# A change to a kernel

A Trainium2 kernel in raw Bass. Each change is traced through the code before it is run; then its result is given, and at the end why.

## The inputs

From the reference program:

~~~python
kernel_name = 'mk_xattn_ffn_d2_seqx_r8_1c0767'
~~~

The reference program's inputs, by name, type and shape:

~~~text
x: float32 [4, 256, 256]
ctx_512: float32 [4, 256, 64]
mask_SxS2_bk1: bool [256, 256]
mask_BxS2_bf0: bool [4, 256]
L0_xattn_W_k: float32 [64, 64]
L0_xattn_b_k: float32 [64]
L0_xattn_ln_gamma: float32 [256]
L0_xattn_ln_beta: float32 [256]
L0_ffn_gate_w: float32 [256, 8]
L0_ffn_w1: float32 [8, 256, 1024]
L0_ffn_b1: float32 [8, 1024]
L0_ffn_w2: float32 [8, 1024, 256]
L0_ffn_b2: float32 [8, 256]
L0_ffn_wd: float32 [8, 256, 32]
L0_ffn_wu: float32 [8, 32, 256]
L0_ffn_sw1: float32 [256, 1024]
L0_ffn_sb1: float32 [1024]
L0_ffn_sw2: float32 [1024, 256]
L0_ffn_sb2: float32 [256]
L0_ffn_swd: float32 [256, 32]
L0_ffn_swu: float32 [32, 256]
L1_xattn_Wq: float32 [64, 64]
L1_xattn_bq: float32 [64]
L1_xattn_Wk: float32 [64, 64]
L1_xattn_bk: float32 [64]
L1_ffn_lut: float32 [16]
L1_ffn_gate_idx: int32 [688, 256]
L1_ffn_up_idx: int32 [688, 256]
L1_ffn_down_idx: int32 [256, 688]
~~~

## The kernel

This version passes the check below. Parts that the changes do not touch are left out, as marked.

~~~python
from contextlib import ExitStack
import concourse.bass as bass
from concourse import mybir
F32 = mybir.dt.float32
F32R = mybir.dt.float32r
BF16 = mybir.dt.bfloat16
I32 = mybir.dt.int32
U32 = mybir.dt.uint32
U8 = mybir.dt.uint8
ALU = mybir.AluOpType
ACT = mybir.ActivationFunctionType
AX = mybir.AxisListType
P = 128
B, S, D = 4, 256, 256
NTOK = B * S
T = NTOK // P
HT = T // 2
DK = D // P
H = 64
E, TOPK, RANK = 8, 2, 32
HID = 1024
CAP = int(NTOK * 1.25 / E)
SLOTS = TOPK * CAP
NF = HID // P
STEPS = NF + 1
UNITS = E + 2
UTOK = NTOK // 2
AHEAD = 6
LAG = 2
RING = 3
INTER, LUTN = 688, 16
NG = -(-INTER // P)
LASTG = INTER - (NG - 1) * P
GATE0, UP0, DOWN0 = 0, DK * INTER, 2 * DK * INTER
LUTW = DOWN0 + NG * D
JOBS = E
JW = LUTW // JOBS
JOPS = 21
# ... lines 39 to 45 stand in the diff
    xbuf = t["xbuf"]
    ctx = ExitStack()
    with ctx:
        def sb(name, shape, dt=F32):
            return ctx.enter_context(nc.sbuf_tensor(name, shape, dt))
        def sem(name):
            return ctx.enter_context(nc.semaphore(name))
        ident = sb("ident", [P, P])
        before = sb("before", [P, P], BF16)
# ... lines 55 to 57 left out
        minus_half = sb("minus_half", [P, 2])
        round_of = sb("round_of", [P, 3, TOPK])
        ctxT = sb("ctxT", [H + 1, NTOK])
        projw = sb("projw", [H + 1, 3, H])
        gamma = sb("gamma", [P, S])
        beta = sb("beta", [P, S])
        gate_w = sb("gate_w", [P, DK, E])
        gate_parts = sb("gate_parts", [P, DK, P], F32R)
        logitsT = sb("logitsT", [2 * E, NTOK])
        logits = sb("logits", [P, T, E])
        b1 = sb("b1", [P, E + 1, NF])
        lut = sb("lut", [P, LUTN])
        x = sb("x", [P, T, D])
        xn = sb("xn", [P, T, ROW])
        scores = sb("scores", [P, T, S])
        mask_u8 = sb("mask_u8", [P, 2, S], U8)
        pad_u8 = sb("pad_u8", [P, B, S], U8)
        mask_add = sb("mask_add", [P, T, S], BF16)
        xT_hi = sb("xT_hi", [P, 2, DK, UTOK], F32R)
        xT_lo = sb("xT_lo", [P, 2, DK, UTOK], F32R)
# ... lines 78 to 84 left out
        h32 = sb("h32", [P, 2 * NF * SLOTS])
        h_hi = sb("h_hi", [P, RING, S], F32R)
        h_lo = sb("h_lo", [P, RING, S], F32R)
        lowrank = sb("lowrank", [P, UTOK])
# ... lines 89 to 95 left out
        gw_lo = sb("gw_lo", [P, LUTW], F32R)
        kT = sb("kT", [H, NTOK])
        outT = sb("outT", [H, 2, S])
        sm = sb("sm", [P, 2, 2, S])
        bst = sb("bst", [P, T, 6])
        mv = sb("mv", [P, 5, T, 2])
        vare = sb("vare", [P, 5, T])
# ... lines 103 to 109 stand in the diff
        top8 = sb("top8", [P, T, E])
        topi = sb("topi", [P, T, E], U32)
        topf = sb("topf", [P, T, TOPK])
        onehot = sb("onehot", [P, T, TOPK, E], BF16)
        ldiff = sb("ldiff", [P, T, E + TOPK])
        lexp = sb("lexp", [P, T, E + TOPK])
        lrs = sb("lrs", [P, T])
        poh = sb("poh", [P, T, TOPK, E])
        pos = sb("pos", [P, T, TOPK])
        base = sb("base", [P, T, TOPK])
        over = sb("over", [P, T, TOPK])
        third_at = sb("third_at", [P, 1])
        slot_i = sb("slot_i", [P, 2, 3], U32)
        put_f = sb("put_f", [P, T, TOPK])
# ... lines 124 to 129 stand in the diff
        hb = [ctx.enter_context(nc.psum_tensor(f"hb{i}", [P, 512], F32)) for i in range(RING)]
        yb = [ctx.enter_context(nc.psum_tensor(f"yb{i}", [P, 512], F32)) for i in range(2)]
        tb = [ctx.enter_context(nc.psum_tensor(f"tb{i}", [P, 512], F32)) for i in range(2)]
        rb = ctx.enter_context(nc.psum_tensor("rb", [P, 512], F32))
        down_banks = (rb, yb[0])
        lt_banks = (rb, tb[0])
        ct_banks = (rb, tb[1])
        sc_banks = (yb[0], yb[1], tb[0], tb[0])
        parts = [bank[:, 0:HT * 2 * E].rearrange("p (t a e) -> p t a e", a=2, e=E) for bank in ct_banks]
        counts = [bank[:, P:P + HT * TOPK * E] for bank in ct_banks]
        x3n_ok = sem("x3n_ok")
        x_in = [sem(f"x_in{b}") for b in range(B)]
        ctx_in = sem("ctx_in")
        ln_in = sem("ln_in")
# ... lines 144 to 151 left out
        xbuf_zero = sem("xbuf_zero")
        scattered = sem("scattered")
        y_out = [sem(f"y_out{q}") for q in range(2)]
        x_kept = sem("x_kept")
        x_back = [sem(f"x_back{b}") for b in range(B)]
        out_done = sem("out_done")
# ... lines 158 to 171 stand in the diff
        outT_mm = sem("outT_mm")
        outT_sb = sem("outT_sb")
        sim_mm = sem("sim_mm")
        sm_step = sem("sm_step")
        nmx_ok = sem("nmx_ok")
        exp_ok = sem("exp_ok")
        xn_ok = sem("xn_ok")
# ... lines 179 to 182 left out
        gate_ok = sem("gate_ok")
# ... lines 184 to 199 left out
        w_hi_ok = sem("w_hi_ok")
        w_lo_ok = sem("w_lo_ok")
        mm1 = sem("mm1")
        h32_ok = sem("h32_ok")
        mm2 = sem("mm2")
        third_mm = sem("third_mm")
# ... lines 206 to 214 stand in the diff
        gu_mm = sem("gu_mm")
        silu_ok = sem("silu_ok")
        prod_ok = sem("prod_ok")
        g_lo_ok = sem("g_lo_ok")
        down_mm = sem("down_mm")
        x4_ok = sem("x4_ok")
# ... lines 221 to 223 left out
        def blocks_of(shared):
            return UTOK // P if shared else SLOTS // P
        def hidden(s, shared, turn):
            if shared:
                at = turn * NF * SLOTS + s % RING * UTOK
                return h32[:, at:at + UTOK]
            at = (turn * NF + s) * SLOTS
            return h32[:, at:at + SLOTS]
        def product(r):
            return h32[:, r * 2 * S:r * 2 * S + S]
        def gate_of(r):
            return h32[:, r * 2 * S + S:(r + 1) * 2 * S]
        def u_is(u, n):
            return isinstance(u, int) and u == n
        def exp_rows(which, b):
            if b < 2:
                return sm[:, b, :, :]
            if which == 0:
                return scores[:, 2 * b:2 * b + 2, :]
            return xg[:, b - 2, 0:2, 0:S]
        def columns_of(shared):
            return UTOK if shared else SLOTS
        @block.sync
        def _(sp):
            for b in range(B):
                sp.dma_start(x[:, 2 * b:2 * b + 2, :],
                             t["x"][b].rearrange("(i p) d -> p i d", p=P)).then_inc(x_in[b], 16)
                if b == 0:
                    sp.dma_start(ctxT[:, :], t["ctxT"]).then_inc(ctx_in, 16)
                    sp.dma_start(projw[:, :, :], t["projw"]).then_inc(ctx_in, 16)
            sp.dma_start(gamma[:, :], t["gamma"]).then_inc(ln_in, 16)
            sp.dma_start(beta[:, :], t["beta"]).then_inc(ln_in, 16)
            sp.dma_start(gate_w[:, :, :], t["gate_w"].rearrange("(k p) e -> p k e", p=P)).then_inc(gate_in, 16)
# ... lines 257 to 264 left out
            sp.wait_ge(zero_ok, 2)
            for e in range(E):
                sp.dma_start(xbuf[e, :, :].rearrange("(a p) d -> p a d", a=4), blank).then_inc(xbuf_zero, 16)
# ... lines 268 to 282 left out
            def load_rows(u, turn, reused=True):
                rows = t["xbuf"][u - 1, :, :]
                sp.wait_ge(scattered, 16 * T * TOPK)
                if u_is(u, 1):
                    sp.wait_ge(sc_mm, B)
# ... lines 288 to 291 left out
                sp.dma_start(xg[0:H, turn, 2, :], rows[2 * P:SLOTS, :]).then_inc(xg_in[turn], 16)
                sp.dma_start(xg[H:P, turn, 2, D:ROW], rows[2 * P:SLOTS, D:ROW]).then_inc(xg_in[turn], 16)
            def keep_x(half):
                ts = slice(HT * half, HT * half + HT)
                rows = t["xacc"][UTOK * half:UTOK * half + UTOK, :]
                sp.dma_start(rows.rearrange("(i p) d -> p i d", p=P), x[:, ts, :]).then_inc(x_kept, 16)
            refill(1, 1, 1)
            sp.wait_ge(xn_ok, T)
# ... lines 300 to 305 left out
            def load_codes(job):
                sp.wait_ge(lk, job * JOPS - JOPS + 4)
                at = slice(job * JW, job * JW + JW) if isinstance(job, int) else bass.ds(job * JW, JW)
# ... lines 309 to 320 left out
            for b in range(B):
                sp.dma_start(x[:, 2 * b:2 * b + 2, :],
                             t["xacc"][S * b:S * b + S, :].rearrange("(i p) d -> p i d", p=P)).then_inc(x_back[b], 16)
            for b in range(B):
                sp.wait_ge(x4_ok, b + 1)
                sp.dma_start(t["out"][b].rearrange("(i p) d -> p i d", p=P), x[:, 2 * b:2 * b + 2, :])\
                    .then_inc(out_done, 16)
# ... lines 328 to 353 stand in the diff
            gp.wait_ge(zero_ok, 1)
            gp.iota(blank[:, :, TOKEN], pattern=[[SLOTS // 4, 4]], base=NTOK + 1, channel_multiplier=1,
                    allow_small_or_imprecise_dtypes=True).then_inc(zero_ok, 1)
            gp.wait_ge(zero_ok, 2)
            gp.memset(third_at[0:H, :], -2.0).then_inc(ones_row, 1)
            gp.memset(third_at[H:P, :], -1.0).then_inc(ones_row, 1)
            gp.wait_ge(ones_row, 2)
            gp.memset(lowrank[:, :], 0.0).then_inc(ones_row, 1)
# ... lines 362 to 396 stand in the diff
                split_lo(j, j)
            gp.wait_ge(xbuf_zero, 16 * E + 16)
            rows = t["xbuf"].rearrange("e s d -> (e s) d")
            def scatter(tile):
                for k in range(TOPK):
                    gp.indirect_dma_start(rows, bass.IndirectOffsetOnAxis(ap=put_i[:, tile, k:k + 1], axis=0),
                                          xn[:, tile, :], None, bounds_check=E * SLOTS - 1, oob_is_err=False)\
                        .then_inc(scattered, 16)
            for half in range(2):
                gp.wait_ge(put_ok, half + 1)
                gp.wait_ge(wtok_ok, half + 1)
                for tile in range(HT * half, HT * half + HT):
                    scatter(tile)
            gp.wait_ge(w_lo_ok, STEPS + SHARE)
            for j in range(STEPS + SHARE, STEPS + AHEAD):
                split_lo(j, j % STEPS)
            acc_third = t["xacc"].rearrange("r (h d) -> (r h) d", d=P)
            def scatter_y(u, turn):
# ... lines 415 to 420 left out
                for c in range(2):
                    gp.indirect_dma_start(t["xacc"], bass.IndirectOffsetOnAxis(ap=slot_i[:, turn, c:c + 1], axis=0),
                                          ysb[:, c, :], None, compute_op=ALU.add).then_inc(y_out[0], 16)
                gp.wait_ge(y_read, u * 3)
                gp.indirect_dma_start(acc_third, bass.IndirectOffsetOnAxis(ap=slot_i[:, turn, 2:3], axis=0),
                                      ysb[:, 2, 0:P], None, compute_op=ALU.add).then_inc(y_out[1], 16)
            def unit(u, turn):
                for s in range(STEPS):
                    split_lo(u * STEPS + s + AHEAD, (s + AHEAD) % STEPS)
# ... lines 430 to 433 left out
            split_lo((E + 1) * STEPS + AHEAD, AHEAD)
            scatter_y(E, 0)
            for s in range(1, STEPS - AHEAD):
                split_lo((E + 1) * STEPS + s + AHEAD, s + AHEAD)
            inv_std(3, 0, 1e-5)
            inv_std(3, 1, 1e-5)
            inv_std(4, 0, 1e-5)
            for n in range(B * NG):
                gp.wait_ge(prod_ok, n + 1)
                r = n % RING
                gp.tensor_tensor(h_lo[:, r, 0:S], product(r), h_hi[:, r, 0:S].bitcast(F32), ALU.subtract)\
                    .then_inc(g_lo_ok, 1)
                if n == 0:
                    inv_std(4, 1, 1e-5)
                elif n == 3:
                    inv_std(3, 2, 1e-5)
                elif n == 4:
                    inv_std(3, 3, 1e-5)
                elif n == 8:
                    inv_std(4, 2, 1e-5)
                elif n == 13:
                    inv_std(4, 3, 1e-5)
        @block.tensor
        def _(pe):
            def keep_busy(n, bank):
                for _ in range(n):
                    pe.matmul(bank[:, S:2 * S], idle_rows[:, 0:P], idle_rows[:, :], start=True, stop=True)
# ... lines 461 to 471 stand in the diff
                for i in range(2):
                    for k in range(2):
                        mm = pe.transpose(tb[b % 2][:, k * S + i * P:k * S + (i + 1) * P],
                                          xn[:, 2 * b + i, k * P:(k + 1) * P], ident[:, :])
# ... lines 476 to 482 stand in the diff
                    mm = pe.matmul(yb[b % 2][0:H, 0:S], kv[:, 2 * b + k, :], pT[:, b % 2, k, :],
                                   start=(k == 0), stop=(k == 1))
# ... lines 485 to 519 stand in the diff
            similar(3)
            pe.wait_ge(pT_sb, B)
            pe.wait_ge(outT_sb, B)
            for w, bank in ((1, tb), (2, yb)):
                for n in range(2):
                    pe.matmul(bank[n][0:H, :], projw[:, w, :], ctxT[:, n * 512:(n + 1) * 512],
                              start=True, stop=True).then_inc(qk_mm, 1)
            def score(b):
# ... lines 528 to 530 left out
                for i in range(2):
                    mm = pe.matmul(sc_banks[b][:, i * S:(i + 1) * S], qT[:, b // 2, b % 2, i * P:(i + 1) * P],
                                   kT[:, b * S:(b + 1) * S], start=True, stop=True)
                mm.then_inc(sc_mm, 1)
            score(0)
            score(1)
            def transpose_rows(rows, blocks, width):
                for k in range(DK):
                    for c in range(blocks):
                        n = min(P, width - c * P)
                        mm = pe.transpose(tb[k][:, c * P:c * P + n], rows(c)[0:n, k * P:(k + 1) * P],
                                          ident[0:n, 0:n])
                mm.then_inc(xT_mm, 1)
            def token_rows(half):
                pe.wait_ge(xn_ok, HT * half + HT)
                if half:
                    pe.wait_ge(xT_lo_ok, 1)
                transpose_rows(lambda c: xn[:, HT * half + c, :], HT, UTOK)
            def logits_of(half):
                pe.wait_ge(xT_lo_ok, half + 1)
                for n in range(2 * DK):
                    k, a = n % DK, (xT_hi, xT_lo)[n // DK]
                    mm = pe.matmul(lt_banks[half][:, :], gate_parts[:, k, :], a[:, half, k, :],
                                   start=(n == 0), stop=(n == 3))
                mm.then_inc(logitsT_mm, 1)
            def logits_rows(half):
                pe.wait_ge(logitsT_sb, half + 1)
                for j in range(HT):
                    at = (HT * half + j) * P
                    mm = pe.transpose(ct_banks[half][:, j * 2 * E:(j + 1) * 2 * E], logitsT[:, at:at + P],
                                      ident[0:2 * E, 0:2 * E])
                mm.then_inc(logits_mm, 1)
            def count(half):
                pe.wait_ge(onehot_ok, half + 1)
                w = TOPK * E
                t0 = HT * half
                pe.matmul(counts[half], before[:, :], onehot[:, t0:t0 + HT, :, :].rearrange("p t k e -> p (t k e)"),
                          start=True, stop=False, skip_group_check=True)
                last = t0 + HT - 2
                for j in range(last + 1):
                    to = max(j + 1 - t0, 0)
                    src = onehot[:, j, :, :].rearrange("p k e -> p (k e)").unsqueeze(1)
                    mm = pe.matmul(counts[half][:, to * w:], ones[:, :], src.broadcast_to([P, HT - to, w]),
# ... lines 574 to 580 stand in the diff
            keep_busy(6, rb)
            token_rows(0)
            logits_of(0)
            def first(g, u, s, shared, turn):
                pe.wait_ge(w_lo_ok, g + 1)
                if not isinstance(g, int) or g >= RING:
                    pe.wait_ge(h32_ok, g - RING + 1)
                n = columns_of(shared)
                terms = [(w, a, k) for k in range(DK) for w, a in ((w_hi, xT_hi), (w_lo, xT_hi), (w_hi, xT_lo))]
                for i, (w, a, k) in enumerate(terms):
                    mm = pe.matmul(hb[s % RING][:, 0:n], w[:, s, k * P:(k + 1) * P], a[:, turn, k, 0:n],
                                   start=(i == 0), stop=(i == len(terms) - 1))
                mm.then_inc(mm1, 1)
            def second(g, s, shared, turn, loads=None):
# ... lines 595 to 597 left out
                for c in range(blocks_of(shared)):
                    rows = slice(c * P, (c + 1) * P)
                    mm = pe.matmul(yb[c // 2][:, (c % 2) * D:(c % 2 + 1) * D],
# ... lines 601 to 603 left out
                mm.then_inc(mm2, 1)
            def third_block(u, turn):
# ... lines 606 to 609 left out
                rows = slice(2 * P, SLOTS)
                for s in range(STEPS):
                    for half in range(2):
                        mm = pe.matmul(yb[1][half * H:(half + 1) * H, 0:P],
# ... lines 614 to 616 left out
                mm.then_inc(third_mm, 1)
# ... lines 618 to 656 left out
            def expert_rows(u, turn):
                pe.wait_ge(xT_lo_ok, u + 1)
                if u_is(u, 1):
                    pe.wait_ge(sc_sb, B)
# ... lines 661 to 679 left out
            def transpose_x3(b):
# ... lines 681 to 685 left out
                for i in range(2):
                    for k in range(DK):
                        mm = pe.transpose(tb[b % 2][:, k * S + i * P:k * S + (i + 1) * P],
                                          xn[:, 2 * b + i, k * P:(k + 1) * P], ident[:, :])
                mm.then_inc(x3T_mm, 1)
            def gate_up(b, f):
# ... lines 692 to 694 left out
                else:
                    pe.wait_ge(prod_ok, n - RING + 1)
                if f == 0:
                    pe.wait_ge(x3T_lo, b + 1)
                for part, first_col in enumerate((GATE0, UP0)):
                    terms = [(w, a, k) for k in range(DK)
                             for w, a in ((gw_hi, xT_hi), (gw_lo, xT_hi), (gw_hi, xT_lo))]
                    for i, (w, a, k) in enumerate(terms):
                        at = first_col + k * INTER + f * P
                        mm = pe.matmul(hb[n % RING][:, part * S:(part + 1) * S], w[:, at:at + P],
                                       a[:, b % 2, k, 0:S], start=(i == 0), stop=(i == len(terms) - 1))
                mm.then_inc(gu_mm, 1)
            def down(b, f):
# ... lines 708 to 713 left out
                K = P if f < NG - 1 else LASTG
                for i in range(2):
                    for j, (h, w) in enumerate(((h_hi, gw_hi), (h_lo, gw_hi), (h_hi, gw_lo))):
                        at = DOWN0 + f * D
                        mm = pe.matmul(down_banks[b % 2][:, i * D:(i + 1) * D], h[0:K, n % RING, i * P:(i + 1) * P],
                                       w[0:K, at:at + D], start=(f == 0 and i == 0 and j == 0),
                                       stop=(f == NG - 1 and j == 2), skip_group_check=True)
                mm.then_inc(down_mm, 1)
            pe.wait_ge(lk, JOBS * JOPS)
            transpose_x3(0)
            for n in range(B * NG + LAG):
                if n < B * NG:
# ... lines 726 to 728 left out
                if n % NG == 4 and n // NG + 1 < B:
                    transpose_x3(n // NG + 1)
        @block.scalar
        def _(act):
            def copy(dst, src, scale=1.0):
                return act.activation(dst, src, ACT.Copy, scale=scale)
            def pT_copy(b):
                act.wait_ge(pT_mm, b + 1)
                if b >= 2:
                    act.wait_ge(outT_mm, b - 1)
                copy(pT[:, b % 2, :, :], tb[b % 2][:, :].rearrange("p (k s) -> p k s", k=2)).then_inc(pT_sb, 1)
            def outT_copy(b):
                act.wait_ge(outT_mm, b + 1)
                if b >= 2:
                    act.wait_ge(sim_mm, b - 1)
                copy(outT[:, b % 2, :], yb[b % 2][0:H, 0:S]).then_inc(outT_sb, 1)
            def exps(which, b):
                for i in range(2):
                    tile = 2 * b + i
                    act.wait_ge(nmx_ok, 2 * (which * B + b) + i + 1)
                    row = exp_rows(which, b)[:, i, :]
                    act.activation(row, row, ACT.Exp, bias=nmx[:, which, tile:tile + 1],
                                   scale=rstd[:, 3, tile:tile + 1] if which else 1.0, accum_out=esum[:, which, tile:tile + 1]).then_inc(exp_ok, 1)
            def split_hi(j, slot, u):
                act.wait_ge(raw1_in[slot // 3], u * 16 + 16)
# ... lines 754 to 795 stand in the diff
                if n < 2:
# ... lines 797 to 804 stand in the diff
            def score_copy(b):
                act.wait_ge(sc_mm, b + 1)
                copy(scores[:, 2 * b:2 * b + 2, :], sc_banks[b][:, :].rearrange("p (i s) -> p i s", i=2),
                     scale=float(H) ** -0.5).then_inc(sc_sb, 1)
            def rows_hi(count, turn, width):
                act.wait_ge(xT_mm, count)
                for k in range(DK):
                    copy(xT_hi[:, turn, k, 0:width], tb[k][:, 0:width]).then_inc(xT_hi_ok, 1)
            def logits_copy(half):
                act.wait_ge(logitsT_mm, half + 1)
                copy(logitsT[:, half * UTOK:(half + 1) * UTOK], lt_banks[half][0:2 * E, :]).then_inc(logitsT_sb, 1)
            def logits_exp(half):
                ts = slice(HT * half, HT * half + HT)
                act.wait_ge(ldiff_ok, half + 1)
                act.activation(lexp[:, ts, :], ldiff[:, ts, :], ACT.Exp).then_inc(lexp_ok, 1)
            score_copy(0)
            score_copy(1)
            exps(0, 3)
            rows_hi(1, 0, UTOK)
            logits_copy(0)
            for j in range(6, STEPS):
                split_hi(j, j, 0)
            logits_exp(0)
            rows_hi(2, 1, UTOK)
            act.wait_ge(bias_in, 16)
            def gelu(u, g, s, shared, turn):
                n = columns_of(shared)
                act.wait_ge(mm1, g + 1)
                if shared:
                    if g >= RING:
                        act.wait_ge(mm2, g - RING + 1)
# ... lines 836 to 845 left out
                bank = hb[s % RING]
# ... lines 847 to 850 left out
                else:
                    act.activation(lowrank[0:RANK, 0:n], bank[0:RANK, 0:n], ACT.Gelu).then_inc(h32_ok, 1)
            def read_y(u, g, turn):
# ... lines 854 to 857 left out
                for c in range(2):
                    copy(ysb[:, c, :], yb[0][:, c * D:(c + 1) * D], scale=wsel[:, turn, c:c + 1]).then_inc(y_read, 1)
# ... lines 860 to 862 left out
                copy(ysb[:, 2, 0:P], yb[1][:, 0:P], scale=wsel[:, turn, 2:3]).then_inc(y_read, 1)
# ... lines 864 to 892 left out
            def x3T_copy(b):
# ... lines 894 to 896 left out
                copy(xT_hi[:, b % 2, :, 0:S], tb[b % 2][:, :].rearrange("p (k s) -> p k s", k=DK)).then_inc(x3T_hi, 1)
            x3T_copy(0)
            for n in range(B * NG):
# ... lines 900 to 904 left out
                act.activation(gate_of(n % RING), hb[n % RING][:, 0:S], ACT.Silu).then_inc(silu_ok, 1)
# ... lines 906 to 908 left out
        def _(dve):
# ... lines 910 to 912 left out
            def stats(stage, tile, src):
                dve.bn_stats(bst[:, tile, :], src).then_inc(bst_ok, 1)
                n_bst["n"] += 1
                dve.wait_ge(bst_ok, n_bst["n"])
                dve.bn_aggr(mv[:, stage, tile, :], bst[:, tile, :]).then_inc(mv_ok[stage], 1)
            def normalise(stage, tile, dst, src, done):
                dve.tensor_scalar(dst, src, mv[:, stage, tile, 0:1], rstd[:, stage, tile:tile + 1],
                                  ALU.subtract, ALU.mult).then_inc(done, 1)
            def own(ins):
                ins.then_inc(sm_step, 1)
                n_sm["n"] += 1
                dve.wait_ge(sm_step, n_sm["n"])
            lut_i = lut[:, :].bitcast(I32)
            low_byte = idx32[:, :].bitcast(U8).rearrange("p (n b) -> p n b", b=4)[:, :, 0]
            def lookup(job, slot):
# ... lines 928 to 937 left out
                def done(n):
# ... lines 939 to 969 left out
                elif slot == 10:
                    done(12)
                    keep_or(C, m1, U)
                elif slot == 11:
                    done(13)
                    pair(Q, 6)
                elif slot == 12:
                    done(14)
                    pair(U, 7)
                elif slot == 13:
                    done(16)
                    keep_or(Q, m1, U)
                elif slot == 14:
                    done(17)
                    keep_or(C, m2, Q)
                elif slot == 15:
                    done(18)
                    keep_or(A, m3, C)
                elif slot == 16:
                    done(19)
                    dve.tensor_copy(gw_hi[:, at], A.bitcast(F32)).then_inc(lk, 1)
                else:
                    done(20)
                    dve.tensor_tensor(gw_lo[:, at], A.bitcast(F32), gw_hi[:, at].bitcast(F32), ALU.subtract)\
                        .then_inc(lk, 1)
            def first_stats(b):
                dve.wait_ge(x_in[b], 16)
                for tile in (2 * b, 2 * b + 1):
                    stats(0, tile, x[:, tile, :])
            def first_norm(b):
# ... lines 1000 to 1031 stand in the diff
                ts = slice(2 * b, 2 * b + 2)
                dve.wait_ge(exp_ok, 2 * (which * B + b) + 2)
                if rows[0] == 0:
                    own(dve.reciprocal(rsum[:, which, ts], esum[:, which, ts]))
                for i in rows:
                    tile = 2 * b + i
                    own(dve.scalar_tensor_tensor(out=x[:, tile, :], in0=exp_rows(which, b)[:, i, :],
                                                 scalar=rsum[:, which, tile:tile + 1], in1=x[:, tile, :],
                                                 op0=ALU.mult, op1=ALU.add))
                    stats(stage, tile, x[:, tile, :])
            def norm_x(stage, b, done):
                dve.wait_ge(rstd_ok[stage], b + 1)
                for tile in (2 * b, 2 * b + 1):
                    normalise(stage, tile, xn[:, tile, 0:D], x[:, tile, :], done)
            def rows_lo(count, turn, width):
                for k in range(DK):
                    dve.wait_ge(xT_hi_ok, (count - 1) * DK + k + 1)
                    ins = dve.tensor_tensor(xT_lo[:, turn, k, 0:width], tb[k][:, 0:width],
                                            xT_hi[:, turn, k, 0:width].bitcast(F32), ALU.subtract)
# ... lines 1051 to 1074 stand in the diff
            n_rt = {"n": 0}
            def rts(ins):
                ins.then_inc(rt, 1)
                n_rt["n"] += 1
            def rt_wait():
                dve.wait_ge(rt, n_rt["n"])
            def choose(half):
                ts = slice(HT * half, HT * half + HT)
                dve.wait_ge(logits_mm, half + 1)
                dve.wait_ge(consts_ok, CONSTS)
                rts(dve.tensor_copy(logits[:, ts, :], parts[half][:, :, 0, :]))
                rt_wait()
                rts(dve.tensor_tensor(logits[:, ts, :], logits[:, ts, :], parts[half][:, :, 1, :], ALU.add))
                rt_wait()
                for tile in range(HT * half, HT * half + HT):
                    rts(dve.max(top8[:, tile, :], logits[:, tile, :]))
                rt_wait()
                for tile in range(HT * half, HT * half + HT):
                    rts(dve.max_index(topi[:, tile, :], top8[:, tile, :], logits[:, tile, :]))
                rts(dve.tensor_tensor(ldiff[:, ts, 0:E], logits[:, ts, :], top8[:, ts, 0:1].broadcast_to([P, HT, E]),
                                      ALU.subtract))
                dve.tensor_tensor(ldiff[:, ts, E:E + TOPK], top8[:, ts, 0:TOPK],
                                  top8[:, ts, 0:1].broadcast_to([P, HT, TOPK]), ALU.subtract).then_inc(ldiff_ok, 1)
                rt_wait()
                rts(dve.tensor_copy(topf[:, ts, :], topi[:, ts, 0:TOPK]))
                rt_wait()
                shape = [P, HT, TOPK, E]
                dve.tensor_tensor(onehot[:, ts, :, :], topf[:, ts, :].unsqueeze(3).broadcast_to(shape),
                                  expert_no[:, :].unsqueeze(1).unsqueeze(1).broadcast_to(shape), ALU.is_equal)\
                    .then_inc(onehot_ok, 1)
                for k in range(TOPK):
                    rts(dve.tensor_scalar(base[:, ts, k:k + 1], topf[:, ts, k:k + 1], float(SLOTS), float(k * CAP),
                                          ALU.mult, ALU.add))
            def route(half):
                ts = slice(HT * half, HT * half + HT)
# ... lines 1110 to 1119 left out
                dve.tensor_tensor(xn[:, ts, D:TOKEN], lexp[:, ts, E:E + TOPK],
                                  lrs[:, ts].unsqueeze(2).broadcast_to([P, HT, TOPK]), ALU.mult).then_inc(wtok_ok, 1)
# ... lines 1122 to 1126 left out
                dve.tensor_copy(put_i[:, ts, :], put_f[:, ts, :]).then_inc(put_ok, 1)
# ... lines 1128 to 1130 left out
            def build_mask(b):
                tiles = slice(2 * b, 2 * b + 2)
# ... lines 1133 to 1140 left out
            def weights_of(u, turn):
# ... lines 1142 to 1145 left out
                dve.tensor_tensor(wrow[:, :, :], xg[:, turn, :, D:TOKEN], round_of[:, :, :], ALU.mult).then_inc(wr_ok, 1)
# ... lines 1147 to 1150 left out
                dve.tensor_scalar(slot_i[:, turn, 2:3], xg[:, turn, 2, TOKEN:ROW], 2.0, third_at[:, 0:1], ALU.mult,
                                  ALU.add).then_inc(slot_ok, 1)
                dve.wait_ge(wr_ok, u)
                dve.tensor_reduce(wsel[:, turn, :], wrow[:, :, :], AX.X, ALU.add).then_inc(wsel_ok, 1)
# ... lines 1155 to 1167 left out
            def add_shared(half):
                dve.wait_ge(mm2, STEPS if half == 0 else UNITS * STEPS)
                for i in range(2):
                    ts = slice(4 * half + 2 * i, 4 * half + 2 * i + 2)
# ... lines 1172 to 1178 left out
            def attend(b):
# ... lines 1180 to 1184 left out
                ts = slice(2 * b, 2 * b + 2)
# ... lines 1186 to 1191 left out
                dve.wait_ge(rstd_ok[3], b + 1)
                dve.tensor_tensor(nmx[:, 1, ts], mx[:, 1, ts], rstd[:, 3, ts], ALU.mult).then_inc(nmx_ok, 2)
            def w_lo_share(s):
                if STEPS - AHEAD <= s < STEPS - AHEAD + SHARE:
# ... lines 1196 to 1198 left out
                    dve.tensor_tensor(w_lo[:, j % STEPS, :], raw1[:, j % STEPS, :],
                                      w_hi[:, j % STEPS, :].bitcast(F32), ALU.subtract).then_inc(w_lo_ok, 1)
# ... lines 1201 to 1229 left out
            def x3T_split(b):
                dve.wait_ge(x3T_hi, b + 1)
                dve.tensor_tensor(xT_lo[:, b % 2, :, 0:S], tb[b % 2][:, :].rearrange("p (k s) -> p k s", k=DK),
                                  xT_hi[:, b % 2, :, 0:S].bitcast(F32), ALU.subtract).then_inc(x3T_lo, 1)
            def finish(b):
                dve.wait_ge(down_mm, (b + 1) * NG)
                ts = slice(2 * b, 2 * b + 2)
                dve.tensor_tensor(x[:, ts, :], x[:, ts, :], down_banks[b % 2][:, :].rearrange("p (c d) -> p c d", c=2),
                                  ALU.add).then_inc(x4_ok, 1)
            x3T_split(0)
            for n in range(B * NG):
# ... lines 1241 to 1243 left out
                if n >= RING:
                    dve.wait_ge(down_mm, n - RING + 1)
                dve.tensor_tensor(h_hi[:, r, 0:S], gate_of(r), hb[r][:, S:2 * S], ALU.mult)
                dve.tensor_tensor(product(r), gate_of(r), hb[r][:, S:2 * S], ALU.mult).then_inc(prod_ok, 1)
# ... lines 1248 to 1278 left out
def kernel(**inputs):
# ... lines 1280 to 1300 left out
    ctxT = np.concatenate([arr("ctx_512").reshape(NTOK, H).T, one])
    projw = np.stack([np.concatenate([arr(w).T, arr(b)[None, :]]) for w, b in
# ... lines 1303 to 1324 left out
~~~

## The check

Each version is built for the chip and then run in the instruction-level simulator with its race detector on. The run must end, and the outputs must be finite and agree with the reference within bounds. A version can fail by a data race, a semaphore race, a deadlock, NaN or inf, wrong values, a read of memory that it has not written, or a refusal by the build. The simulator fills memory that was never written with NaN and refuses most reads of bytes that still belong to an earlier tile.

## Change 1, to the kernel above

~~~diff
--- before.py
+++ after.py
@@ -39,7 +39,7 @@
 SHARE = 3
 BIG = 1.0e6
 LOWEST = -3.4028235e38
-CONSTS = 9 + E
+CONSTS = 8 + E
 TOKEN = D + TOPK
 ROW = TOKEN + 1
 def program(nc, t):
@@ -103,7 +103,8 @@
         rstd = sb("rstd", [P, 5, T])
         mx = sb("mx", [P, 2, T])
         nmx = sb("nmx", [P, 2, T])
-        nmr = sb("nmr", [P, T])
+        ssq = sb("ssq", [P, T])
+        ctx_sum = sb("ctx_sum", [H, B])
         dead = sb("dead", [P, T])
         esum = sb("esum", [P, 2, T])
         rsum = sb("rsum", [P, 2, T])
@@ -124,6 +125,7 @@
         put_i = sb("put_i", [P, T, TOPK], U32)
         blank = h32[0:SLOTS // 4, NF * SLOTS:NF * SLOTS + 4 * ROW].rearrange("p (a d) -> p a d", a=4)
         kvT = h32[0:H, 0:NTOK]
+        ctxc = h32[0:H, NTOK:2 * NTOK]
         kv = ysb[:, :, :].rearrange("p a b -> p (a b)")[:, 0:T * H].rearrange("p (t h) -> p t h", h=H)
         pT = xg[:, :, 0:2, 0:S]
         qT = xg[0:H, :, 0:2, 0:S]
@@ -158,14 +160,18 @@
         zero_ok = sem("zero_ok")
         raw_consts = sem("raw_consts")
         consts_ok = sem("consts_ok")
+        ident_ok = sem("ident_ok")
         idle_ok = sem("idle_ok")
         ones_row = sem("ones_row")
         bst_ok = sem("bst_ok")
         mv_ok = [sem(f"mv_ok{i}") for i in range(5)]
         vare_ok = sem("vare_ok")
         rstd_ok = [sem(f"rstd_ok{i}") for i in range(5)]
-        proj_mm = sem("proj_mm")
-        proj_sb = sem("proj_sb")
+        ctxc_ok = sem("ctxc_ok")
+        kvT_mm = sem("kvT_mm")
+        kvT_sb = sem("kvT_sb")
+        kv_mm = sem("kv_mm")
+        kv_sb = sem("kv_sb")
         p_ok = sem("p_ok")
         pT_mm = sem("pT_mm")
         pT_sb = sem("pT_sb")
@@ -206,9 +212,8 @@
         y_read = sem("y_read")
         shared_read = sem("shared_read")
         lk = sem("lk")
-        nmr_ok = sem("nmr_ok")
+        ssq_ok = sem("ssq_ok")
         sm_in = sem("sm_in")
-        gain_ok = sem("gain_ok")
         x3T_mm = sem("x3T_mm")
         x3T_hi = sem("x3T_hi")
         x3T_lo = sem("x3T_lo")
@@ -328,26 +333,48 @@
             sp.wait_ge(out_done, 16 * B)
         @block.gpsimd
         def _(gp):
-            gp.memset(blank, 0.0).then_inc(zero_ok, 1)
+            gp.memset(minus_half[:, :], -0.5).then_inc(consts_ok, 1)
             gp.memset(ident[:, :], 0.0).then_inc(raw_consts, 1)
             gp.memset(before[:, :], 1.0).then_inc(raw_consts, 1)
+            gp.memset(blank, 0.0).then_inc(zero_ok, 1)
+            gp.wait_ge(raw_consts, 1)
+            gp.affine_select(out=ident[:, :], in_=ident[:, :], compare_op=ALU.not_equal, fill=1.0,
+                             base=0, pattern=[[-1, P]], channel_multiplier=1).then_inc(ident_ok, 1)
+            done = {"vare": 0}
+            def powers(stage, b):
+                ts = slice(2 * b, 2 * b + 2)
+                done["vare"] += 1
+                gp.wait_ge(vare_ok, done["vare"])
+                gp.tensor_tensor(rstd[:, stage, ts], vare[:, stage, ts], minus_half[:, :], ALU.pow)\
+                    .then_inc(rstd_ok[stage], 1)
+            def inv_std(stage, b, eps):
+                ts = slice(2 * b, 2 * b + 2)
+                gp.wait_ge(mv_ok[stage], 2 * b + 2)
+                gp.tensor_scalar(vare[:, stage, ts], mv[:, stage, ts, 1], eps, None, ALU.add).then_inc(vare_ok, 1)
+                powers(stage, b)
+            def inv_sim(b):
+                ts = slice(2 * b, 2 * b + 2)
+                gp.wait_ge(ssq_ok, 2 * b + 2)
+                gp.tensor_scalar(vare[:, 1, ts], ssq[:, ts], 1.0 / S, S * 1e-6 * S * S, ALU.mult, ALU.add)\
+                    .then_inc(vare_ok, 1)
+                powers(1, b)
             gp.memset(ones[:, :], 1.0).then_inc(consts_ok, 1)
-            gp.memset(minus_half[:, :], -0.5).then_inc(consts_ok, 1)
             gp.memset(xg[:, :, 2, :], 0.0).then_inc(consts_ok, 1)
+            gp.wait_ge(consts_ok, 1)
+            inv_std(0, 0, 1e-5)
             gp.iota(xn[:, :, TOKEN], pattern=[[P, T]], base=1, channel_multiplier=1,
                     allow_small_or_imprecise_dtypes=True).then_inc(consts_ok, 1)
             gp.memset(round_of[:, 0, 0:1], 1.0).then_inc(raw_consts, 1)
             gp.memset(round_of[:, 0, 1:2], 0.0).then_inc(raw_consts, 1)
             gp.memset(round_of[:, 1:3, 0:1], 0.0).then_inc(raw_consts, 1)
             gp.memset(round_of[:, 1:3, 1:2], 1.0).then_inc(raw_consts, 1)
+            inv_std(0, 1, 1e-5)
             for e in range(E):
                 gp.memset(expert_no[:, e:e + 1], float(e)).then_inc(consts_ok, 1)
             gp.wait_ge(raw_consts, 6)
             gp.memset(round_of[0:CAP - P, 1, 0:1], 1.0).then_inc(consts_ok, 1)
             gp.memset(round_of[0:CAP - P, 1, 1:2], 0.0).then_inc(consts_ok, 1)
             gp.memset(gate_parts[:, :, :].bitcast(F32), 0.0).then_inc(consts_ok, 1)
-            gp.affine_select(out=ident[:, :], in_=ident[:, :], compare_op=ALU.not_equal, fill=1.0,
-                             base=0, pattern=[[-1, P]], channel_multiplier=1).then_inc(consts_ok, 1)
             gp.affine_select(out=before[:, :], in_=before[:, :], compare_op=ALU.is_gt, fill=0.0,
                              base=0, pattern=[[1, P]], channel_multiplier=-1).then_inc(consts_ok, 1)
             gp.wait_ge(consts_ok, CONSTS)
@@ -362,35 +389,24 @@
             gp.wait_ge(ones_row, 3)
             gp.memset(lowrank[H:H + 1, :], 1.0).then_inc(ones_row, 1)
             gp.wait_ge(ones_row, 4)
-            done = {"vare": 0}
-            def inv_std(stage, b, eps):
-                ts = slice(2 * b, 2 * b + 2)
-                gp.wait_ge(mv_ok[stage], 2 * b + 2)
-                gp.tensor_scalar(vare[:, stage, ts], mv[:, stage, ts, 1], eps, None, ALU.add).then_inc(vare_ok, 1)
-                done["vare"] += 1
-                gp.wait_ge(vare_ok, done["vare"])
-                gp.tensor_tensor(rstd[:, stage, ts], vare[:, stage, ts], minus_half[:, :], ALU.pow)\
-                    .then_inc(rstd_ok[stage], 1)
             def split_lo(j, slot):
                 gp.wait_ge(w_hi_ok, j + 1)
                 gp.tensor_tensor(w_lo[:, slot, :], raw1[:, slot, :], w_hi[:, slot, :].bitcast(F32), ALU.subtract)\
                     .then_inc(w_lo_ok, 1)
-            def gain(b):
-                gp.wait_ge(sm_in, 2 * b + 2)
-                both = exp_rows(0, b)
-                gp.tensor_tensor(both, both, gamma[:, :].unsqueeze(1).broadcast_to([P, 2, S]), ALU.mult)\
-                    .then_inc(gain_ok, 1)
-            for b in range(B):
-                inv_std(0, b, 1e-5)
-            gp.wait_ge(ln_in, 32)
-            for b in range(B):
-                inv_std(1, b, S * 1e-6)
-                split_lo(b, b)
-                gain(b)
+            inv_std(0, 2, 1e-5)
+            inv_std(0, 3, 1e-5)
+            inv_sim(0)
+            split_lo(0, 0)
+            inv_sim(1)
+            split_lo(1, 1)
+            inv_sim(2)
+            split_lo(2, 2)
             inv_std(2, 0, 1e-5)
+            inv_sim(3)
+            split_lo(3, 3)
             inv_std(2, 1, 1e-5)
-            for j in range(4, STEPS - 3):
-                split_lo(j, j)
+            split_lo(4, 4)
+            split_lo(5, 5)
             inv_std(2, 2, 1e-5)
             inv_std(2, 3, 1e-5)
             for j in range(6, STEPS):
@@ -461,11 +477,18 @@
             pe.wait_ge(idle_ok, 1)
             keep_busy(20, yb[1])
             pe.wait_ge(ctx_in, 32)
-            for n in range(2):
-                pe.matmul(hb[n][0:H, :], projw[:, 0, :], ctxT[:, n * 512:(n + 1) * 512], start=True, stop=True)\
-                    .then_inc(proj_mm, 1)
-            pe.wait_ge(consts_ok, CONSTS)
+            def values(half):
+                for j in range(HT * half, HT * half + HT):
+                    mm = pe.matmul((hb[2], rb)[half][:, j * H:(j + 1) * H],
+                                   ctxT[:, j * P:(j + 1) * P], projw[:, 0, :], start=True, stop=True)
+                mm.then_inc(kv_mm, 1)
+            def project(n):
+                pe.wait_ge(ctxc_ok, 2 * n + 2)
+                pe.matmul(hb[n][0:H, :], projw[0:H, 0, :], ctxc[:, n * 512:(n + 1) * 512], start=True, stop=True)\
+                    .then_inc(kvT_mm, 1)
             def transpose_p(b):
+                if b == 0:
+                    pe.wait_ge(ident_ok, 1)
                 pe.wait_ge(p_ok, 2 * b + 2)
                 if b >= 2:
                     pe.wait_ge(pT_sb, b - 1)
@@ -476,7 +499,7 @@
                 mm.then_inc(pT_mm, 1)
             def mix(b):
                 pe.wait_ge(pT_sb, b + 1)
-                pe.wait_ge(proj_sb, 3 + b)
+                pe.wait_ge(kv_sb, b // 2 + 1)
                 if b >= 2:
                     pe.wait_ge(outT_sb, b - 1)
                 for k in range(2):
@@ -485,35 +508,26 @@
                 mm.then_inc(outT_mm, 1)
             def similar(b):
                 pe.wait_ge(outT_sb, b + 1)
+                pe.wait_ge(kvT_sb, b // 2 + 1)
                 if b == RING:
                     pe.wait_ge(sm_in, 2)
                 for i in range(2):
                     mm = pe.matmul(hb[b % RING][:, i * S:(i + 1) * S], outT[:, b % 2, i * P:(i + 1) * P],
                                    kvT[:, b * S:(b + 1) * S], start=True, stop=True)
                 mm.then_inc(sim_mm, 1)
-            def values(b):
-                for j in (2 * b, 2 * b + 1):
-                    mm = pe.matmul(hb[2][:, j * H:(j + 1) * H] if b == 0 else rb[:, j * H:(j + 1) * H],
-                                   ctxT[:, j * P:(j + 1) * P], projw[:, 0, :], start=True, stop=True)
-                mm.then_inc(proj_mm, 1)
-            keep_busy(12, yb[1])
+            values(0)
+            project(0)
             transpose_p(0)
-            values(0)
+            values(1)
+            mix(0)
             transpose_p(1)
-            keep_busy(3, yb[1])
-            mix(0)
-            values(1)
-            keep_busy(2, yb[1])
             similar(0)
             mix(1)
+            project(1)
             transpose_p(2)
-            values(2)
-            keep_busy(3, yb[0])
             similar(1)
             mix(2)
             transpose_p(3)
-            values(3)
-            keep_busy(3, yb[1])
             similar(2)
             mix(3)
             keep_busy(3, yb[0])
@@ -574,7 +588,8 @@
                                    start=False, stop=(j == last), skip_group_check=True)
                 mm.then_inc(counts_mm, 1)
             pe.wait_ge(gate_ok, 2)
-            pe.wait_ge(proj_sb, 2 + B)
+            pe.wait_ge(consts_ok, CONSTS)
+            pe.wait_ge(kv_sb, 2)
             pe.wait_ge(exp_ok, 4)
             keep_busy(16, rb)
             pe.wait_ge(xn_ok, 2)
@@ -754,42 +769,42 @@
                 if not isinstance(j, int) or j >= STEPS:
                     act.wait_ge(mm1, j - STEPS + 1)
                 copy(w_hi[:, slot, :], raw1[:, slot, :]).then_inc(w_hi_ok, 1)
-            def standard_sim(b):
-                act.wait_ge(nmr_ok, b + 1)
+            def squares(b):
+                act.wait_ge(sim_mm, b + 1)
                 for i in range(2):
                     tile = 2 * b + i
-                    act.activation(exp_rows(0, b)[:, i, :], hb[b % RING][:, i * S:(i + 1) * S], ACT.Identity,
-                                   bias=nmr[:, tile:tile + 1], scale=rstd[:, 1, tile:tile + 1]).then_inc(sm_in, 1)
-            for n in range(2):
-                act.wait_ge(proj_mm, n + 1)
-                copy(kvT[:, n * 512:(n + 1) * 512], hb[n][0:H, :]).then_inc(proj_sb, 1)
+                    act.activation(exp_rows(0, b)[:, i, :], hb[b % RING][:, i * S:(i + 1) * S], ACT.Square,
+                                   accum_out=ssq[:, tile:tile + 1]).then_inc(ssq_ok, 1)
+            def values_copy(half):
+                act.wait_ge(kv_mm, half + 1)
+                tiles = slice(HT * half, HT * half + HT)
+                copy(kv[:, tiles, :], (hb[2], rb)[half][:, :].rearrange("p (t h) -> p t h", h=H)[:, tiles, :])\
+                    .then_inc(kv_sb, 1)
+            def kvT_copy(n):
+                act.wait_ge(kvT_mm, n + 1)
+                copy(kvT[:, n * 512:(n + 1) * 512], hb[n][0:H, :]).then_inc(kvT_sb, 1)
+            values_copy(0)
+            kvT_copy(0)
+            pT_copy(0)
+            values_copy(1)
+            outT_copy(0)
+            pT_copy(1)
+            squares(0)
+            outT_copy(1)
+            kvT_copy(1)
+            pT_copy(2)
+            squares(1)
+            outT_copy(2)
+            pT_copy(3)
+            exps(0, 0)
+            squares(2)
+            outT_copy(3)
             act.wait_ge(gate_in, 16)
             act.wait_ge(consts_ok, CONSTS)
             copy(gate_parts[:, :, 0:E], gate_w[:, :, :]).then_inc(gate_ok, 1)
-            pT_copy(0)
-            def values_copy(b):
-                act.wait_ge(proj_mm, 3 + b)
-                bank = hb[2] if b == 0 else rb
-                copy(kv[:, 2 * b:2 * b + 2, :],
-                     bank[:, :].rearrange("p (t h) -> p t h", h=H)[:, 2 * b:2 * b + 2, :]).then_inc(proj_sb, 1)
-            values_copy(0)
-            pT_copy(1)
-            outT_copy(0)
-            values_copy(1)
-            pT_copy(2)
-            outT_copy(1)
-            values_copy(2)
             split_hi(0, 0, 0)
-            standard_sim(0)
-            pT_copy(3)
-            outT_copy(2)
-            values_copy(3)
+            squares(3)
             split_hi(1, 1, 0)
-            standard_sim(1)
-            exps(0, 0)
-            outT_copy(3)
-            split_hi(2, 2, 0)
-            standard_sim(2)
             exps(0, 1)
             for n in range(4):
                 act.wait_ge(qk_mm, n + 1)
@@ -797,8 +812,8 @@
                     copy(qT[:, n, :, :], tb[n][0:H, :].rearrange("p (k s) -> p k s", k=2)).then_inc(qk_sb, 1)
                 else:
                     copy(kT[:, (n - 2) * 512:(n - 1) * 512], yb[n - 2][0:H, :]).then_inc(qk_sb, 1)
+            split_hi(2, 2, 0)
             split_hi(3, 3, 0)
-            standard_sim(3)
             exps(0, 2)
             for j in range(4, STEPS - 3):
                 split_hi(j, j, 0)
@@ -1000,32 +1015,37 @@
                 dve.wait_ge(rstd_ok[0], b + 1)
                 for tile in (2 * b, 2 * b + 1):
                     normalise(0, tile, xn[:, tile, 0:D], x[:, tile, :], p_ok)
+            def centre(b):
+                cols = slice(b * S, (b + 1) * S)
+                if b == 0:
+                    dve.wait_ge(ctx_in, 32)
+                own(dve.tensor_reduce(ctx_sum[:, b:b + 1], ctxT[0:H, cols], AX.X, ALU.add))
+                dve.tensor_scalar(ctxc[:, cols], ctxT[0:H, cols], float(S), ctx_sum[:, b:b + 1], ALU.mult, ALU.subtract)\
+                    .then_inc(ctxc_ok, 1)
             first_stats(0)
+            centre(0)
+            centre(1)
+            first_norm(0)
             first_stats(1)
-            first_norm(0)
+            centre(2)
+            centre(3)
+            first_norm(1)
             first_stats(2)
-            first_norm(1)
             first_stats(3)
             first_norm(2)
             first_norm(3)
-            dve.wait_ge(gate_ok, 1)
-            dve.tensor_tensor(gate_parts[:, :, E:2 * E], gate_w[:, :, :], gate_parts[:, :, 0:E].bitcast(F32),
-                              ALU.subtract).then_inc(gate_ok, 1)
             dve.wait_ge(ln_in, 32)
-            def sim_stats(b):
-                dve.wait_ge(sim_mm, b + 1)
+            def sim_rows(b):
+                dve.wait_ge(rstd_ok[1], b + 1)
                 for i in range(2):
-                    stats(1, 2 * b + i, hb[b % RING][:, i * S:(i + 1) * S])
-            def offsets(b):
-                ts = slice(2 * b, 2 * b + 2)
-                dve.wait_ge(rstd_ok[1], b + 1)
-                dve.scalar_tensor_tensor(out=nmr[:, ts], in0=mv[:, 1, ts, 0], scalar=-1.0,
-                                         in1=rstd[:, 1, ts], op0=ALU.mult, op1=ALU.mult).then_inc(nmr_ok, 1)
-            def sim_rows(b):
-                dve.wait_ge(gain_ok, b + 1)
+                    tile = 2 * b + i
+                    dve.scalar_tensor_tensor(out=exp_rows(0, b)[:, i, :], in0=hb[b % RING][:, i * S:(i + 1) * S],
+                                             scalar=rstd[:, 1, tile:tile + 1], in1=gamma[:, :],
+                                             op0=ALU.mult, op1=ALU.mult).then_inc(sm_in, 1)
                 for i in range(2):
                     col = slice(2 * b + i, 2 * b + i + 1)
                     row = exp_rows(0, b)[:, i, :]
+                    dve.wait_ge(sm_in, 2 * b + i + 1)
                     own(dve.tensor_tensor_reduce(row, row, beta[:, :], 1.0, LOWEST, ALU.add, ALU.max, mx[:, 0, col]))
                     dve.tensor_scalar(nmx[:, 0, col], mx[:, 0, col], -1.0, 0.0, ALU.mult, ALU.add).then_inc(nmx_ok, 1)
             def add_probs(which, b, stage, rows=(0, 1)):
@@ -1051,24 +1071,19 @@
                 ins.then_inc(xT_lo_ok, 1)
             dve.wait_ge(lut_in, 16)
             own(dve.tensor_tensor(lut_x[:, :], lut_i[:, 0:LUTN:2], lut_i[:, 1:LUTN:2], ALU.bitwise_xor))
-            sim_stats(0)
-            offsets(0)
-            sim_stats(1)
-            offsets(1)
             sim_rows(0)
-            sim_stats(2)
-            offsets(2)
+            dve.wait_ge(gate_ok, 1)
+            dve.tensor_tensor(gate_parts[:, :, E:2 * E], gate_w[:, :, :], gate_parts[:, :, 0:E].bitcast(F32),
+                              ALU.subtract).then_inc(gate_ok, 1)
             sim_rows(1)
             add_probs(0, 0, 2)
-            sim_stats(3)
-            offsets(3)
             sim_rows(2)
             add_probs(0, 1, 2)
             norm_x(2, 0, xn_ok)
+            norm_x(2, 1, xn_ok)
             sim_rows(3)
-            norm_x(2, 1, xn_ok)
+            rows_lo(1, 0, UTOK)
             add_probs(0, 2, 2)
-            rows_lo(1, 0, UTOK)
             add_probs(0, 3, 2)
             norm_x(2, 2, xn_ok)
             norm_x(2, 3, xn_ok)
~~~

### Trace

Step 1. The hunks in the diff's order.
- CONSTS goes from 9+E to 8+E.
- `nmr` goes; `ssq` [P,T] and `ctx_sum` [H,B] come.
- `ctxc` is a new view of h32, columns NTOK to 2*NTOK.
- Semaphores: `ident_ok`, `ctxc_ok`, `kvT_mm/sb`, `kv_mm/sb` and `ssq_ok` come; `proj_mm/sb`, `nmr_ok` and `gain_ok` go.
- GpSimd: `minus_half` moves first, the `ident` select moves up, `inv_sim` replaces the stage-1 `inv_std`, `gain` goes, and `split_lo` calls are interleaved.
- TensorE: `values(half)` writes hb[2] or rb; `project(n)` writes hb[n]; the `mix` and `similar` waits change; most keep_busy calls go; the CONSTS wait moves down.
- ScalarE: `squares` and `kvT_copy` come and `values_copy` is rewritten, in a new order.
- VectorE: `centre` comes, `sim_rows` is rewritten, and `sim_stats` and `offsets` go.

Step 2. Does CONSTS agree with its increments? They are minus_half 1, ones 1, xg 1, iota 1, expert_no 8, round_of 2, gate_parts 1, before 1: 16 = 8+8. The `ident` select now feeds `ident_ok`. `gp.wait_ge(raw_consts, 1)` is meant for the `ident` memset, the first increment of that semaphore. `gp.wait_ge(consts_ok, 1)` is meant for minus_half, also first. All come from one GpSimd queue, where each core runs strictly in order, so the first increment belongs to the first instruction.

Step 3. Does `ctxc` collide in h32? CAP = 160 and SLOTS = 320, so blank covers columns 2560 to 3596. kvT is 0 to 1024 and ctxc 1024 to 2048. These are disjoint. Other views of h32 may stand in left-out lines.

Step 4. Are `centre` and `project` sound? `own(dve.tensor_reduce(...))` waits for its sum before `ctx_sum[:, b:b + 1]` is used as a pointer scalar, so the stale-scalar hazard of the Trainium skill's VectorE page is met by a wait. `project(n)` waits `ctxc_ok` 2n+2, so both batches of its 512 columns are written. With kv centred over S and scaled by S, each similarity row has mean zero and variance ssq/S, scaled by S*S. The added `S * 1e-6 * S * S` scales the old S*1e-6 in the same way. Dropping the bias row through `projw[0:H, 0, :]` is right, since centring removes a constant. The values agree.

Step 5. Can the new orders block? GpSimd's `inv_std(0, 0)` needs mv_ok[0] of 2, from `first_stats(0)`, which needs only x_in. VectorE then centres (ctx_in is issued early by SP) and waits rstd_ok[0] of 1, already on its way. `inv_sim(0)` needs `squares(0)`, which needs similar(0), which needs outT_copy(0) and kvT_copy(0); both precede squares(0) on ScalarE. `exps(0, 0)` needs sim_rows(0), hence inv_sim(0), which stands before `split_lo(0, 0)`. split_hi(0) comes later on ScalarE, after squares(2) and outT_copy(3), neither of which needs GpSimd's split. similar(3) waits `sm_in` of 2, from sim_rows(0). inv_sim(1) comes after split_lo(0) and before exps(0,1); inv_sim(2) comes before split_lo(2). No cycle appears in the printed lines.

Step 6. PSUM bank reuse on TensorE, with its order: values(0) to hb[2]; project(0) to hb[0]; transpose_p(0); values(1) to rb; mix(0); transpose_p(1); similar(0) to hb[0]; mix(1); project(1) to hb[1]; transpose_p(2); similar(1) to hb[1]; mix(2); transpose_p(3); similar(2) to hb[2].
- hb[0]: similar(0) waits `kvT_sb` of 0//2+1 = 1, the increment of kvT_copy(0), the reader of hb[0]. This one is closed by `pe.wait_ge(kvT_sb, b // 2 + 1)`.
- hb[2]: values_copy(0) gives kv_sb 1, and mix(0) waits it before similar(2). Closed.

Step 7. hb[1]: does similar(1) wait for kvT_copy(1)? project(1) writes hb[1][0:64, 0:512]. kvT_copy(1) reads it through `copy(kvT[:, n * 512:(n + 1) * 512], hb[n][0:H, :])` and raises kvT_sb to 2. similar(1) then writes hb[1 % 3] = hb[1], columns 0 to 511 on all 128 partitions. Its wait is b // 2 + 1 = 1//2+1 = 1, which kvT_copy(0) has already met. That count suits the kvT columns read (256 to 511, from the first half), not the bank written.

Step 8. Does another wait order it? similar(1) also waits `outT_sb` 2, from outT_copy(1). On ScalarE the order is `squares(0)`, `outT_copy(1)`, `kvT_copy(1)`, `pT_copy(2)`: outT_copy(1) stands before kvT_copy(1). Between project(1) and similar(1), transpose_p(2) waits p_ok 6 (VectorE) and `pT_sb` b-1 = 1, long since met. So no TensorE wait before similar(1) rests on kvT_copy(1) or anything after it on ScalarE. The first that does is mix(2), by pT_sb 3, one step too late. Queue order on TensorE orders project(1) against similar(1), not the ScalarE read.

Step 9. What follows? outT_copy(1) completes, releases similar(1), and ScalarE starts kvT_copy(1) at about the same time. TensorE writes hb[1] while ScalarE reads it, in the same bank and quadrants 0 and 1. The Trainium skill's PSUM page says nothing arbitrates such an overlap and that bank × quadrant must be guarded by semaphore. A late p_ok 6 may separate the two in time, but it orders nothing, and the race detector judges by order.

Step 10. Remaining places. The exp_rows write in sim_rows follows `squares` through ssq_ok, inv_sim and rstd_ok[1]. The hb reads in sim_rows are two-input operations with one PSUM input, which is legal. For similar(3) on hb[0], sm_in of 2 covers sim_rows(0)'s reads, and those come after squares(0). rb is copied by values_copy(1) before kv_sb 2, waited before keep_busy(16, rb). vare and rstd are issued in order on one queue, with counted waits. These hold.

Step 11. Weighing: one fault is found, an unordered read and write of hb[1] between kvT_copy(1) and similar(1), present on every schedule as a missing order. No deadlock or build refusal is met before it. The forecast is a data race.

Verdict before the run: it fails with a data race (chance of passing: 4 in 100).

### Result

The version failed with a data race.

~~~text
PsumBankConflict: PSUM bank conflict (core 0): Activation READ(hb1) and the earlier PE WRITE(hb1) both use PSUM bank 1, partitions 0-31, and nothing orders them: the earlier instruction is PE instruction #50 and engine Activation is only synchronized with PE instructions through #44.
Prior Instruction I-852 :  PE Matmult out=[dt.float32@hb1_set+256:[[512, 128], [1, 256]]] in=[dt.float32@h32_set+256:[[5120, 64], [1, 256]], dt.float32@outT_set+384:[[512, 64], [1, 128]]] start_tensor_calc=True stop_tensor_calc=True tile_size=(64, 128) tile_position=(0, 0)  update:S[sim_mm]++1
Current Instruction I-2371 : ACT Activation wait:S[kvT_mm]>=2 out=[dt.float32@h32_set+512:[[5120, 64], [1, 512]]] in=[dt.float32@hb1_set:[[512, 64], [1, 512]], 0, 1, 0] func=ActivationFunctionType.Copy  update:S[kvT_sb]++1
~~~

## Trying a fix

Step 7 found this fault. The prior PE matmult, #50, is similar(1) writing hb1 and raising sim_mm; the current Activation read is kvT_copy(1), waiting kvT_mm of 2 and raising kvT_sb to 2. Activation has synchronized with PE only through #44. The wait must count both the kvT columns and the bank's reader.

~~~diff
--- before.py
+++ after.py
@@ -509,5 +509,5 @@
             def similar(b):
                 pe.wait_ge(outT_sb, b + 1)
-                pe.wait_ge(kvT_sb, b // 2 + 1)
+                pe.wait_ge(kvT_sb, min(b, 1) + 1)
                 if b == RING:
                     pe.wait_ge(sm_in, 2)
~~~

The count becomes 1, 2, 2, 2 for the four batches, so similar(1) follows kvT_copy(1), while hb[0] keeps its wait. No cycle arises: project(1) precedes similar(1) on TensorE, and squares(0), which precedes kvT_copy(1) on ScalarE, needs only similar(0). similar(3) still waits for the last reader of hb[0]. A later fault hidden by the first, perhaps in a view of h32 among left-out lines, is the remaining risk. Chance of passing: 85 in 100.

The patched version passed the check.

The run confirms that the raised count ends the reported conflict and that the new order does not deadlock; the patched version was not run on a chip. The patch cures the fault: `similar(1)` can write its bank only after the copy has read it. It gives up the possible overlap of that matmul with `kvT_copy(1)`, which the shared bank forbids anyway. The change is otherwise kept, and the printed lines show no other place to mend.

## Why change 1 failed

The rule is that two engines on one PSUM bank and quadrant must be ordered, by the Trainium skill's PSUM page; a wait for the operand's columns does not free the bank being overwritten. Before the change `mix` waited `proj_sb` of 3 + b, so both projection banks had been read before any `similar`. A chip is at risk too: that page reports `PSUM_COLLISION` and wrong reads on overlap. Whether the two accesses meet in time there was not run.

The trace in hindsight. The cause was reached rightly. Steps 7 and 8 decided it, and both hold. Recounting CONSTS (16), CAP 160, SLOTS 320, blank 2560 to 3596 and ctxc 1024 to 2048 agrees. Step 3 left other h32 views to unprinted lines, and step 5 spoke only for printed lines; the patched version, which changes only that wait, settles both doubts for the check. No second fault showed.

To carry over. When a PSUM bank is reused after a copy is moved later, check that the new writer's wait covers the copy that reads that bank, and not only the copy that yields its operand.
